# A change to a kernel

A Trainium2 kernel in Tile for eight cores. Each change is traced through the code before it is run; then its result is given, and at the end why.

## The inputs

From the reference program:

~~~python
kernel_name = 'mk_flamingo_gated_d1_seqx_r4_a2100c'
~~~

The reference program's inputs, by name, type and shape, before any split over the cores:

~~~text
x: bfloat16 [32, 128, 512]
ctx_512: bfloat16 [32, 128, 128]
g_xattn: bfloat16 [1]
g_ffn: bfloat16 [1]
L0_ffn_Wr: bfloat16 [512, 7]
L0_ffn_br: bfloat16 [7]
L0_ffn_gate_bias: bfloat16 [7]
L0_ffn_Wup: bfloat16 [7, 512, 512]
L0_ffn_bup: bfloat16 [7, 512]
L0_ffn_Wgate: bfloat16 [7, 512, 512]
L0_ffn_bgate: bfloat16 [7, 512]
L0_ffn_Wdown: bfloat16 [7, 512, 512]
L0_ffn_bdown: bfloat16 [7, 512]
L0_ffn_Wsu: bfloat16 [512, 512]
L0_ffn_bsu: bfloat16 [512]
L0_ffn_Wsg: bfloat16 [512, 512]
L0_ffn_bsg: bfloat16 [512]
L0_ffn_Wsd: bfloat16 [512, 512]
L0_ffn_bsd: bfloat16 [512]
~~~

## The kernel

This version passes the check below. Lines that stand in the diff are not repeated here, as marked.

~~~python
from contextlib import ExitStack
import concourse.bass as bass
import concourse.tile as tile
from concourse import dve_ops, mybir
from concourse.libnrt import PhysicalAddress, logical_to_physical_core_id
from concourse.replica_groups import get_dma_mask_from_physical
F32 = mybir.dt.float32
BF16 = mybir.dt.bfloat16
I32 = mybir.dt.int32
U32 = mybir.dt.uint32
U16 = mybir.dt.uint16
ACTF = mybir.ActivationFunctionType
ALU = mybir.AluOpType
AX = mybir.AxisListType
NB = 4
E = 7
def input_shard_spec():
# ... lines 18 to 39 stand in the diff
    out = outs[0]
    with ExitStack() as st:
        const = st.enter_context(tc.tile_pool(name="const", bufs=1))
        wpool = st.enter_context(tc.tile_pool(name="w", bufs=1))
        small = st.enter_context(tc.tile_pool(name="small", bufs=2))
        psp = st.enter_context(tc.tile_pool(name="psp", bufs=1, space=bass.MemoryType.PSUM))
        work = st.enter_context(tc.tile_pool(name="work", bufs=2))
        def pt(shape, dt, name):
            return psp.tile(shape, dt, name=name, tag="pt", bufs=2)
        def pbig(shape, name):
            return psp.tile(shape, F32, name=name, tag="big", bufs=2)
        def pacc(name):
            return psp.tile([128, 2, 512], F32, name=name, tag="acc", bufs=1)
        call = const.tile([128, NB, 128], BF16, name="call")
        nc.sync.dma_start(out=call[:], in_=ctx[:, :, :].rearrange("b t d -> t b d"))
        xs = []
        for b in range(NB):
            xt = const.tile([128, 512], BF16, name=f"x{b}")
            (nc.scalar if b % 2 == 0 else nc.sync).dma_start(out=xt[:], in_=x[b])
            xs.append(xt)
        gts = const.tile([128, 2], BF16, name="gts")
        rb = const.tile([128, 2, 8], BF16, name="rb")
        nc.gpsimd.memset(rb[:], -1.0e30)
        wr = const.tile([128, 4, 8], BF16, name="wr")
# ... lines 64 to 69 stand in the diff
        nc.sync.dma_start(out=rb[:, 0, 0:E], in_=ins["L0_ffn_br"][:].partition_broadcast(128))
        nc.sync.dma_start(out=rb[:, 1, 0:E], in_=ins["L0_ffn_gate_bias"][:].partition_broadcast(128))
        W = {}
        def load_w(key, ap):
            t = wpool.tile([128, 4, 512], BF16, name=f"w_{key[0]}_{key[1]}")
            nc.sync.dma_start(out=t[:], in_=ap.rearrange("(k p) n -> p k n", p=128))
            W[key] = t
        load_w(("u", 7), ins["L0_ffn_Wsu"][:, :])
        load_w(("g", 7), ins["L0_ffn_Wsg"][:, :])
        load_w(("d", 7), ins["L0_ffn_Wsd"][:, :])
        for e in range(E):
# ... lines 81 to 108 stand in the diff
            nc.gpsimd.memset(t[:], 1.0)
            nc.gpsimd.tensor_copy(t[:, :, 0:16], call[:, b, :].rearrange("p (k d) -> p k d", d=16))
            cp.append(t)
# ... lines 112 to 204 stand in the diff
        posm = [const.tile([128, 2, 8], F32, name=f"posm{g}") for g in range(2)]
# ... lines 206 to 259 stand in the diff
                for k in range(4):
                    nc.tensor.matmul(
# ... lines 262 to 316 stand in the diff
            for eng, nm in ((nc.tensor, "pe"), (nc.scalar, "act"), (nc.vector, "dve")):
                _, (n, n2) = nc.values_load_multi_w_load_instructions(
                    cnts[g][0:1, e, :], engines=[eng.engine], min_val=1, max_val=512,
                    skip_runtime_bounds_check_because=why)
                r = [eng.shape_register((i % 8) * 4 + k) for k in range(3)]
                eng.move_shape(r, [[(1, n)], [(1, n2)], [(1, n), (256, 4)]])
                regs[nm, g, e], regs[nm + "2", g, e], regs[nm + "4", g, e] = r
# ... lines 324 to 330 stand in the diff
                return
            load_regs(i, g, e)
            S = work.tile([128, 2, 256], BF16, name="S", bufs=3)
            for t in range(2):
                nc.gpsimd.tensor_scalar(
                    out=S[:, t, :], in0=iota256[:], scalar1=posm[g][:, t, e : e + 1], scalar2=None, op0=ALU.is_equal)
            ps = pt([128, 512], F32, "pst")
            nc.tensor.matmul(
                ps[:, 0:256], lhsT=sel[:, e, :], rhs=wpT[g][:].rearrange("p t c -> p (t c)"), start=True, stop=True)
            for c in range(2):
                for t in range(2):
                    nc.tensor.matmul(
                        ps[:, 256 + c : 257 + c], lhsT=S[:, t, c * 128 : (c + 1) * 128], rhs=wpb[g][:, t, e : e + 1],
                        start=(t == 0), stop=(t == 1))
            ST = work.tile([128, 2, 256], BF16, name="ST", bufs=5)
# ... lines 346 to 351 stand in the diff
            for m in range(4):
                for t in range(2):
                    nc.tensor.matmul(
                        dyn(px[:, m, :], "pe", g, e), lhsT=xns[g][:, t, m * 128 : (m + 1) * 128],
# ... lines 356 to 361 stand in the diff
            for m in range(4):
                for k in range(4):
                    nc.tensor.matmul(
                        dyn(p[:, m, :], "pe", g, e), lhsT=W[kind, e][:, k, m * 128 : (m + 1) * 128],
                        rhs=dyn(src[:, k, :], "pe", g, e), start=(k == 0), stop=(k == 3))
            return p
        def stage_u(i, g, e):
            s = state[i]
            p = ffn_up(i, g, e, "u", s["x"])
            s["u"] = work.tile([128, 4, 256], BF16, name="u", bufs=3)
            for m in range(4):
# ... lines 373 to 378 stand in the diff
            sg = work.tile([128, 4, 256], BF16, name="sg")
            for m in range(4):
# ... lines 381 to 394 stand in the diff
            accs[g] = pacc(f"acc{g}")
            return True
        accs = {}
        def stage_dn(i, g, e):
            s = state[i]
            gg = s["gg"]
            if e == 7:
                st0 = first(g)
                for t in range(2):
                    for k in range(4):
                        nc.tensor.matmul(
                            accs[g][:, t, :], lhsT=gg[:, k, t * 128 : (t + 1) * 128], rhs=W["d", 7][:, k, :],
                            start=st0 and k == 0, stop=False)
                    nc.tensor.matmul(accs[g][:, t, :], lhsT=wpT[g][:, t, :], rhs=bdn[:], start=False, stop=False)
                return
            y = work.tile([128, 2, 512], BF16, name="y", bufs=3)
            for c in range(2):
                py = pt([128, 512], F32, "py")
                for k in range(4):
                    o, w = py[:], W["d", e][:, k, :]
                    if c:
                        o, w = o.shape_from_register(regs["pe2", g, e]), w.shape_from_register(regs["pe2", g, e])
                    nc.tensor.matmul(
                        o, lhsT=gg[:, k, c * 128 : (c + 1) * 128], rhs=w, start=(k == 0), stop=(k == 3))
                if c == 0:
                    nc.scalar.mul(y[:, 0, :], py[:], s["pr"][:, 0:1])
                else:
                    r = regs["act2", g, e]
                    nc.scalar.activation(
                        y[:, 1, :].shape_from_register(r), py[:].shape_from_register(r), ACTF.Identity, scale=s["pr"][:, 1:2])
            s["y"] = y
        def stage_c(i, g, e, last, cc):
            s = state[i]
            if e == 7:
                return
            st0 = first(g)
            for t in range(2):
                for c in range(2):
                    o, w = accs[g][:, t, :], s["y"][:, c, :]
                    if c:
                        o, w = o.shape_from_register(regs["pe2", g, e]), w.shape_from_register(regs["pe2", g, e])
                    nc.tensor.matmul(
                        o, lhsT=s["ST"][:, c, t * 128 : (t + 1) * 128], rhs=w, start=st0 and c == 0,
                        stop=last and c == 1)
                if last:
                    finish_tile(g, t, cc)
        every = nc.dram_tensor("every", [2, 2, 7, 128, 512], BF16)
        o4 = out[:, :, :].rearrange("(r g b) t h -> g b r t h", g=2, b=2)
        ET = mybir.EngineType
        def finish_tile(g, t, cc):
            res = work.tile([128, 512], BF16, name="res")
            nc.vector.scalar_tensor_tensor(
                out=res[:], in0=accs[g][:, t, :], scalar=tg[:, 1:2], in1=x1s[g][:, t, :], op0=ALU.mult, op1=ALU.add)
            ev = every[g, t]
            recv = cc.sems[2 * g + t]
            for arm in tc.SwitchCoreId([ET.Pool, ET.SP], n=256):
                rank = arm.logical % 8
                base = arm.logical - rank
                if rank:
                    phys = logical_to_physical_core_id(base, arm.node_id_4)
                    pa = PhysicalAddress.from_phys(phys, node_id=arm.node_id_4)
                    mask = get_dma_mask_from_physical(arm.pa.phys, phys)
                    cc.remote_dma(
                        ev[rank - 1], res[:], remote_sem=recv, pid=pa.pnc, routing_id=pa.rid, dma_engine_mask=mask)
                else:
                    if g == 0 and t == 0:
                        cc.wait_entry_barrier(synchronizes=[every[:, :, :, :, :]])
                    n = 0
                    for r in range(1, 8):
                        sp = logical_to_physical_core_id(base + r, arm.node_id_4)
                        n += bin(get_dma_mask_from_physical(sp, arm.pa.phys)).count("1")
# ... lines 466 to 489 stand in the diff
            if i < N:
# ... lines 491 to 496 stand in the diff
            if j >= 0:
                g, e = jobs[j]
# ... lines 499 to 519 stand in the diff
~~~

## The check

Each version is built for the chip and then run in the instruction-level simulator with its race detector on. The run must end, and the outputs must be finite and agree with the reference within bounds. A version can fail by a data race, a semaphore race, a deadlock, NaN or inf, wrong values, a read of memory that it has not written, or a refusal by the build. The simulator fills memory that was never written with NaN and refuses most reads of bytes that still belong to an earlier tile. Tile gives a tile its slot at its first write; tiles of one tag take their slots in the order in which the code first writes them, while other ready work may be reordered; a deadlock over slots is found when the kernel is built.

## Change 1, to the kernel above

~~~diff
--- before.py
+++ after.py
@@ -18,22 +18,34 @@
     ax = ("core_a", "core_b", "hbm")
     return {"x": (ax, None, None), "ctx_512": (ax, None, None)}
 KLIM = 200.0
-def rsqrt(nc, pool, var, n, tag):
+def rsqrt(nc, pool, var, n, tag, res):
     v = pool.tile([128, n], F32, name=f"rs_v{tag}")
     y = pool.tile([128, n], F32, name=f"rs_y{tag}")
     t = pool.tile([128, n], F32, name=f"rs_t{tag}")
+    res.append(y)
     nc.vector.tensor_scalar(out=v[:], in0=var, scalar1=1e-5, scalar2=None, op0=ALU.add)
+    yield
     nc.vector.tensor_scalar(
         out=y[:].bitcast(I32), in0=v[:].bitcast(I32), scalar1=1, scalar2=None, op0=ALU.logical_shift_right
     )
+    yield
     nc.vector.tensor_scalar(
         out=y[:].bitcast(I32), in0=y[:].bitcast(I32), scalar1=-1.0, scalar2=float(0x5F3759DF), op0=ALU.mult, op1=ALU.add
     )
     for _ in range(2):
+        yield
         nc.vector.tensor_tensor(out=t[:], in0=y[:], in1=y[:], op=ALU.mult)
+        yield
         nc.vector.scalar_tensor_tensor(out=t[:], in0=t[:], scalar=-0.5, in1=v[:], op0=ALU.mult, op1=ALU.mult)
+        yield
         nc.vector.scalar_tensor_tensor(out=y[:], in0=t[:], scalar=1.5, in1=y[:], op0=ALU.add, op1=ALU.mult)
-    return y
+    yield
+def drain(*gens):
+    gens = list(gens)
+    while gens:
+        for g in list(gens):
+            if next(g, gens) is gens:
+                gens.remove(g)
 def kernel(tc: tile.TileContext, ins: dict, outs: list) -> None:
     nc = tc.nc
     x, ctx = ins["x"], ins["ctx_512"]
@@ -64,6 +76,7 @@
         bst = const.tile([64, 128], BF16, name="bst")
         bdn = const.tile([16, 512], BF16, name="bdn")
         nc.gpsimd.memset(wr[:], 0.0)
+        nc.gpsimd.memset(bdn[:], 0.0)
         nc.sync.dma_start(out=gts[:, 0:1], in_=ins["g_xattn"][:].partition_broadcast(128))
         nc.sync.dma_start(out=gts[:, 1:2], in_=ins["g_ffn"][:].partition_broadcast(128))
         nc.sync.dma_start(out=wr[:, :, 0:E], in_=ins["L0_ffn_Wr"][:, :].rearrange("(k p) e -> p k e", p=128))
@@ -81,28 +94,12 @@
             load_w(("u", e), ins["L0_ffn_Wup"][e])
             load_w(("g", e), ins["L0_ffn_Wgate"][e])
             load_w(("d", e), ins["L0_ffn_Wdown"][e])
-        def iota(shape, pattern, cm, name, dt=F32, base=0):
-            t = const.tile(shape, dt, name=name)
-            nc.gpsimd.iota(t[:], pattern=pattern, base=base, channel_multiplier=cm, allow_small_or_imprecise_dtypes=True)
-            return t
         onesb = const.tile([128, 256], BF16, name="onesb")
         nc.vector.memset(onesb[:], 1.0)
         ident = const.tile([128, 128], BF16, name="ident")
         nc.gpsimd.affine_select(
             out=ident[:], in_=onesb[:, 0:128], pattern=[[-1, 128]], compare_op=ALU.is_equal, fill=0.0, base=0,
             channel_multiplier=1)
-        ksq = work.tile([128, NB * 128], F32, name="ksq", tag="P")
-        nc.scalar.activation(ksq[:], call[:].rearrange("p b d -> p (b d)"), ACTF.Square)
-        kn = const.tile([128, 32], F32, name="kn")
-        nc.vector.tensor_reduce(out=kn[:], in_=ksq[:].rearrange("p (k d) -> p k d", d=16), axis=AX.X, op=ALU.add)
-        kok = const.tile([128, 32], BF16, name="kok")
-        nc.vector.tensor_scalar(out=kok[:], in0=kn[:], scalar1=KLIM, scalar2=None, op0=ALU.is_le)
-        pf = pt([128, 32], F32, "pf")
-        nc.tensor.matmul(pf[:], lhsT=onesb[:, 0:128], rhs=kok[:], start=True, stop=True)
-        kmin = const.tile([128, 1], F32, name="kmin")
-        nc.vector.tensor_reduce(out=kmin[:], in_=pf[:], axis=AX.X, op=ALU.min)
-        kflag = const.tile([128, 1], I32, name="kflag")
-        nc.vector.tensor_scalar(out=kflag[:], in0=kmin[:], scalar1=127.5, scalar2=None, op0=ALU.is_lt)
         xnp, cp, vvs = [], [], []
         for b in range(NB):
             t = const.tile([128, 8, 32], BF16, name=f"cp{b}")
@@ -112,93 +109,24 @@
             t = const.tile([128, 2, 4, 4, 32], BF16, name=f"xnp{b}")
             (nc.vector if b < 2 else nc.gpsimd).memset(t[:], 0.0)
             xnp.append(t)
-        def ln1_stats(bb, pool, tag):
-            mv = pool.tile([128, len(bb), 2], F32, name=f"mv{tag}")
-            for k, b in enumerate(bb):
-                bs = small.tile([128, 6], F32, name="bs")
-                nc.vector.bn_stats(bs[:], xs[b][:])
-                nc.vector.bn_aggr(mv[:, k, :], bs[:])
-            r = rsqrt(nc, pool, mv[:, :, 1], len(bb), tag)
-            return {b: (mv[:, k, 0:1], r[:, k : k + 1]) for k, b in enumerate(bb)}
-        def ln1(b, dst, stats):
-            for s in range(2):
-                nc.vector.tensor_scalar(
-                    out=dst[:, s, :, :, 0:16].rearrange("p g k d -> p k g d"),
-                    in0=xs[b][:, s * 256 : s * 256 + 256].rearrange("p (k g d) -> p k g d", g=4, d=16),
-                    scalar1=stats[b][0], scalar2=stats[b][1], op0=ALU.subtract, op1=ALU.mult,
-                )
-        def qk_transposes(b, xq):
-            kT = work.tile([128, 2, 128], BF16, name="kT", bufs=4)
-            qT = work.tile([128, 2, 4, 128], BF16, name="qT", bufs=4)
-            pk = pt([128, 2, 128], BF16, "pk")
-            for s in range(2):
-                nc.tensor.transpose(pk[:, s, :], cp[b][:, s * 4 : s * 4 + 4, :].rearrange("p k d -> p (k d)"), ident[:])
-            nc.vector.tensor_copy(kT[:], pk[:])
-            pq = pt([128, 2, 4, 128], BF16, "pq")
-            for s in range(2):
-                for g in range(4):
-                    nc.tensor.transpose(pq[:, s, g, :], xq[:, s, g].rearrange("p k d -> p (k d)"), ident[:])
-            nc.vector.tensor_copy(qT[:], pq[:])
-            return kT, qT
-        flag = nc.values_load(
-            kflag[0:1, 0:1], engines=[mybir.EngineType.PE, mybir.EngineType.DVE], min_val=0, max_val=1,
-            skip_runtime_bounds_check_because="a comparison writes 0 or 1")
-        with tc.If(flag > 0):
-            xq = work.tile([128, 2, 4, 4, 32], BF16, name="xq", tag="P")
-            nc.vector.memset(xq[:], 0.0)
-            slow = ln1_stats(range(NB), small, "s")
-            for b in range(NB):
-                ln1(b, xq, slow)
-                kT, qT = qk_transposes(b, xq)
-                for s in range(2):
-                    mneg = small.tile([128, 4, 4], F32, name="mneg")
-                    for j in range(4):
-                        ps = pt([128, 4, 128], F32, "ps")
-                        for g in range(4):
-                            nc.tensor.matmul(
-                                ps[:, g, :], lhsT=qT[32 * j : 32 * j + 16, s, g, :], rhs=kT[32 * j : 32 * j + 16, s, :],
-                                start=True, stop=True)
-                        nc.vector.tensor_reduce(out=mneg[:, :, j], in_=ps[:], axis=AX.X, op=ALU.max)
-                    nc.vector.tensor_scalar(
-                        out=xnp[b][:, s, :, :, 16], in0=mneg[:], scalar1=-1.0, scalar2=None, op0=ALU.mult)
         tg = const.tile([128, 2], F32, name="tg")
-        nc.scalar.activation(tg[:], gts[:], ACTF.Tanh)
         for b in range(NB):
-            t = const.tile([128, 8, 17], BF16, name=f"vv{b}")
-            nc.gpsimd.memset(t[:], 1.0)
+            vvs.append(const.tile([128, 8, 17], BF16, name=f"vv{b}"))
+            nc.gpsimd.memset(vvs[b][:], 1.0)
+        def make_vv(b):
             nc.gpsimd.tensor_scalar(
-                out=t[:, :, 0:16], in0=call[:, b, :].rearrange("p (k d) -> p k d", d=16), scalar1=tg[:, 0:1],
+                out=vvs[b][:, :, 0:16], in0=call[:, b, :].rearrange("p (k d) -> p k d", d=16), scalar1=tg[:, 0:1],
                 scalar2=None, op0=ALU.mult)
-            vvs.append(t)
         nc.scalar.dma_start(out=bst[0:28, :], in_=ins["L0_ffn_bup"][:, :].rearrange("e (k p) -> (e k) p", p=128))
         nc.scalar.dma_start(out=bst[28:32, :], in_=ins["L0_ffn_bsu"][:].rearrange("(k p) -> k p", p=128))
         nc.scalar.dma_start(out=bst[32:60, :], in_=ins["L0_ffn_bgate"][:, :].rearrange("e (k p) -> (e k) p", p=128))
         nc.scalar.dma_start(out=bst[60:64, :], in_=ins["L0_ffn_bsg"][:].rearrange("(k p) -> k p", p=128))
-        nc.gpsimd.memset(bdn[:], 0.0)
         nc.scalar.dma_start(out=bdn[0:7, :], in_=ins["L0_ffn_bdown"][:, :])
         nc.scalar.dma_start(out=bdn[7:8, :], in_=ins["L0_ffn_bsd"][:].rearrange("(o h) -> o h", o=1))
         ub = const.tile([128, 128], BF16, name="ub")
         bT = const.tile([128, 64], F32, name="bT")
-        iota8 = iota([128, 8], [[1, 8]], 0, "iota8")
-        iota256 = iota([128, 256], [[1, 256]], 0, "iota256", BF16)
-        slot = iota([128, 2], [[128, 2]], 1, "slot")
         sel = const.tile([16, E, 128], BF16, name="sel")
         ggs = [const.tile([128, 4, 256], BF16, name=f"gg{i}") for i in range(3)]
-        def moe_constants():
-            nc.gpsimd.affine_select(
-                out=ub[:], in_=onesb[:, 0:128], pattern=[[1, 128]], compare_op=ALU.is_gt, fill=0.0, base=0,
-                channel_multiplier=-1)
-            nc.vector.scalar_tensor_tensor(
-                out=ub[:], in0=ident[:], scalar=-1024.0, in1=ub[:], op0=ALU.mult, op1=ALU.add)
-            pb = pt([128, 64], BF16, "pb")
-            nc.tensor.transpose(pb[:], bst[:], ident[0:64, 0:64])
-            nc.vector.tensor_copy(bT[:], pb[:])
-            nc.gpsimd.memset(sel[:], 1.0)
-            nc.gpsimd.affine_select(
-                out=sel[:], in_=sel[:], pattern=[[-1, E], [0, 128]], compare_op=ALU.is_equal, fill=0.0, base=-8,
-                channel_multiplier=1)
-            for t in ggs:
-                nc.gpsimd.memset(t[:], 0.0)
         x1s = [const.tile([128, 2, 512], F32, name=f"x1_{g}") for g in range(2)]
         xns = [const.tile([128, 2, 512], BF16, name=f"xn_{g}") for g in range(2)]
         xTs = [const.tile([128, 4, 256], BF16, name=f"xT{g}") for g in range(2)]
@@ -206,54 +134,144 @@
         wpb = [const.tile([128, 2, 16], BF16, name=f"wpb{g}") for g in range(2)]
         wpT = [const.tile([16, 2, 128], BF16, name=f"wpT{g}") for g in range(2)]
         cnts = [const.tile([128, 8, 2], I32, name=f"cnt{g}") for g in range(2)]
-        Ps = {}
-        def scores(b):
-            kT, qT = qks[b]
-            Ps[b] = P = work.tile([128, 8, 512], BF16, name="P", tag="P")
+        dummy = const.tile([128, 1], F32, name="dummy")
+        iota8 = const.tile([128, 8], I32, name="iota8")
+        iota256 = const.tile([128, 256], BF16, name="iota256")
+        slot = const.tile([128, 2], F32, name="slot")
+        def pool_constants():
+            for t, pat, cm in ((iota8, [[1, 8]], 0), (iota256, [[1, 256]], 0), (slot, [[128, 2]], 1)):
+                nc.gpsimd.iota(t[:], pattern=pat, base=0, channel_multiplier=cm, allow_small_or_imprecise_dtypes=True)
+            nc.gpsimd.affine_select(
+                out=ub[:], in_=onesb[:, 0:128], pattern=[[1, 128]], compare_op=ALU.is_gt, fill=0.0, base=0,
+                channel_multiplier=-1)
+            nc.gpsimd.affine_select(
+                out=ub[:], in_=ub[:], pattern=[[1, 128]], compare_op=ALU.not_equal, fill=-1024.0, base=0,
+                channel_multiplier=-1)
+            for g in range(2):
+                nc.gpsimd.memset(wpb[g][:, :, 7:8], 1.0)
+            nc.gpsimd.memset(sel[:], 1.0)
+            nc.gpsimd.affine_select(
+                out=sel[:], in_=sel[:], pattern=[[-1, E], [0, 128]], compare_op=ALU.is_equal, fill=0.0, base=-8,
+                channel_multiplier=1)
+            for t in ggs:
+                nc.gpsimd.memset(t[:], 0.0)
+        mvs = {}
+        rs = {}
+        def bn(b, pool, tag=""):
+            bs = small.tile([128, 6], F32, name="bs", bufs=4)
+            nc.vector.bn_stats(bs[:], xs[b][:])
+            return bs
+        def aggr(b, bs, mv):
+            nc.vector.bn_aggr(mv[:, b % mv.shape[1], :], bs[:])
+        def ln1(b, dst, mv, r, ss=(0, 1)):
+            k = b % mv.shape[1]
+            for s in ss:
+                nc.vector.tensor_scalar(
+                    out=dst[:, s, :, :, 0:16].rearrange("p g k d -> p k g d"),
+                    in0=xs[b][:, s * 256 : s * 256 + 256].rearrange("p (k g d) -> p k g d", g=4, d=16),
+                    scalar1=mv[:, k, 0:1], scalar2=r[:, k : k + 1], op0=ALU.subtract, op1=ALU.mult,
+                )
+        kTs = [const.tile([128, 2, 128], BF16, name=f"kT{b}") for b in range(NB)]
+        qTs = [const.tile([128, 2, 4, 128], BF16, name=f"qT{b}") for b in range(NB)]
+        def k_pe(b):
+            pk = pt([128, 2, 128], BF16, "pk")
             for s in range(2):
-                for jp in range(2):
-                    sc = pbig([128, 2, 512], "sc")
-                    for jj in range(2):
-                        j = jp * 2 + jj
-                        nc.tensor.matmul(
-                            sc[:, jj, :], lhsT=kT[32 * j : 32 * j + 17, s, :],
-                            rhs=qT[32 * j : 32 * j + 17, s].rearrange("p g t -> p (g t)"), start=True, stop=True,
-                        )
-                    k0 = s * 4 + jp * 2
-                    nc.scalar.activation(P[:, k0 : k0 + 2, :], sc[:], ACTF.Exp, scale=0.25)
+                nc.tensor.transpose(pk[:, s, :], cp[b][:, s * 4 : s * 4 + 4, :].rearrange("p k d -> p (k d)"), ident[:])
+            return pk
+        def q_pe(b, xq):
+            pq = pt([128, 2, 4, 128], BF16, "pq")
+            for s in range(2):
+                for g in range(4):
+                    nc.tensor.transpose(pq[:, s, g, :], xq[:, s, g].rearrange("p k d -> p (k d)"), ident[:])
+            return pq
+        def slow_maxima():
+            xq = work.tile([128, 2, 4, 4, 32], BF16, name="xq", tag="P")
+            nc.vector.memset(xq[:], 0.0)
+            mv = small.tile([128, NB, 2], F32, name="mvs")
+            for b in range(NB):
+                aggr(b, bn(b, small), mv)
+            r = []
+            drain(rsqrt(nc, small, mv[:, :, 1], NB, "s", r))
+            for b in range(NB):
+                ln1(b, xq, mv, r[0])
+                pk = k_pe(b)
+                nc.vector.tensor_copy(kTs[b][:], pk[:])
+                pq = q_pe(b, xq)
+                nc.vector.tensor_copy(qTs[b][:], pq[:])
+                for s in range(2):
+                    mneg = small.tile([128, 4, 4], F32, name="mneg")
+                    for j in range(4):
+                        ps = pt([128, 4, 128], F32, "ps")
+                        for g in range(4):
+                            nc.tensor.matmul(
+                                ps[:, g, :], lhsT=qTs[b][32 * j : 32 * j + 16, s, g, :],
+                                rhs=kTs[b][32 * j : 32 * j + 16, s, :], start=True, stop=True)
+                        nc.vector.tensor_reduce(out=mneg[:, :, j], in_=ps[:], axis=AX.X, op=ALU.max)
+                    nc.vector.tensor_scalar(
+                        out=xnp[b][:, s, :, :, 16], in0=mneg[:], scalar1=-1.0, scalar2=None, op0=ALU.mult)
+        Ps = [None] * NB
+        def score(b, q):
+            s, jp = q // 2, q % 2
+            if q == 0:
+                Ps[b] = work.tile([128, 8, 512], BF16, name="P", tag="P")
+            sc = pbig([128, 2, 512], "sc")
+            for jj in range(2):
+                j = jp * 2 + jj
+                nc.tensor.matmul(
+                    sc[:, jj, :], lhsT=kTs[b][32 * j : 32 * j + 17, s, :],
+                    rhs=qTs[b][32 * j : 32 * j + 17, s].rearrange("p g t -> p (g t)"), start=True, stop=True,
+                )
+            k0 = s * 4 + jp * 2
+            nc.scalar.activation(Ps[b][:, k0 : k0 + 2, :], sc[:], ACTF.Exp, scale=0.25)
+        pos_ = {}
         def values(b):
-            P = Ps[b]
-            pa = pacc("po") if b < 2 else pbig([128, 2, 512], "po")
-            po = pa[:, :, 0:272].rearrange("p f (h d) -> p f h d", d=17)
+            pa = pacc("po")
+            pos_[b] = po = pa[:, :, 0:272].rearrange("p f (h d) -> p f h d", d=17)
             for k in range(8):
                 for g in range(4):
                     nc.tensor.matmul(
-                        po[:, k // 4, (k % 4) * 4 + g, :], lhsT=P[:, k, g * 128 : (g + 1) * 128],
+                        po[:, k // 4, (k % 4) * 4 + g, :], lhsT=Ps[b][:, k, g * 128 : (g + 1) * 128],
                         rhs=vvs[b][:, k, :], start=True, stop=True,
                     )
+        aos = {}
+        def g_norm(b):
+            po = pos_[b]
             rec = small.tile([128, 2, 16], F32, name="rec")
             nc.vector.reciprocal(rec[:], po[:, :, :, 16])
-            ao = work.tile([128, 512], F32, name="ao")
+            yield
+            aos[b] = ao = work.tile([128, 512], F32, name="ao")
             nc.vector.tensor_tensor(
                 out=ao[:].rearrange("p (f h d) -> p f h d", f=2, d=16),
                 in0=po[:, :, :, 0:16], in1=rec[:].unsqueeze(3).to_broadcast([128, 2, 16, 16]), op=ALU.mult,
             )
-            (nc.vector if b == 1 else nc.gpsimd).tensor_tensor(out=x1s[b // 2][:, b % 2, :], in0=ao[:], in1=xs[b][:], op=ALU.add)
-        def ln2(b):
+            yield
+        def g_ln2(b, lag=0):
             g, t = b // 2, b % 2
             x1, xT, xn2 = x1s[g][:, t, :], xTs[g], xns[g][:, t, :]
+            (nc.gpsimd if b > 1 else nc.vector).tensor_tensor(out=x1, in0=aos[b][:], in1=xs[b][:], op=ALU.add)
+            for _ in range(1 + lag):
+                yield
             mv2 = small.tile([128, 2], F32, name="mv2")
             bs2 = small.tile([128, 6], F32, name="bs2")
             nc.vector.bn_stats(bs2[:], x1)
+            yield
             nc.vector.bn_aggr(mv2[:], bs2[:])
-            rs2 = rsqrt(nc, small, mv2[:, 1:2], 1, "b")
+            yield
+            r = []
+            yield from rsqrt(nc, small, mv2[:, 1:2], 1, "b", r)
             nc.vector.tensor_scalar(
-                out=xn2, in0=x1, scalar1=mv2[:, 0:1], scalar2=rs2[:], op0=ALU.subtract, op1=ALU.mult)
+                out=xn2, in0=x1, scalar1=mv2[:, 0:1], scalar2=r[0][:], op0=ALU.subtract, op1=ALU.mult)
+            for _ in range(1 + lag):
+                yield
             px = pt([128, 4, 128], BF16, "px")
             for k in range(4):
                 nc.tensor.transpose(px[:, k, :], xn2[:, k * 128 : (k + 1) * 128], ident[:])
+            for _ in range(1 + lag):
+                yield
             nc.vector.tensor_copy(xT[:, :, t * 128 : (t + 1) * 128], px[:])
-        def router(g):
+            for _ in range(1 + lag):
+                yield
+        def g_router(g, lag=0):
             xT = xTs[g]
             pg = pt([128, 2, 8], F32, "pg")
             for t in range(2):
@@ -262,55 +280,79 @@
                         pg[:, t, :], lhsT=xT[:, k, t * 128 : (t + 1) * 128], rhs=wr[:, k, :],
                         start=(k == 0), stop=(k == 3),
                     )
+            for _ in range(1 + lag):
+                yield
             gate = small.tile([128, 2, 8], F32, name="gate")
             bg = small.tile([128, 2, 8], F32, name="bg")
             nc.vector.tensor_tensor(
                 out=gate[:], in0=pg[:], in1=rb[:, 0:1, :].to_broadcast([128, 2, 8]), op=ALU.add)
+            yield
             nc.vector.tensor_tensor(
                 out=bg[:], in0=gate[:], in1=rb[:, 1:2, :].to_broadcast([128, 2, 8]), op=ALU.add)
+            yield
             mx = small.tile([128, 2, 8], F32, name="mx")
             mi = small.tile([128, 2, 8], U32, name="mi")
             for t in range(2):
-                nc.vector.max_with_indices(mx[:, t, :], mi[:, t, :], bg[:, t, :])
-            mif = small.tile([128, 2, 2], F32, name="mif")
-            nc.vector.tensor_copy(mif[:], mi[:, :, 0:2])
+                nc.vector.max(out=mx[:, t, :], in_=bg[:, t, :])
+            yield
+            for t in range(2):
+                nc.vector.max_index(out=mi[:, t, :], in_max=mx[:, t, :], in_values=bg[:, t, :])
+            yield
             oh = small.tile([128, 2, 2, 8], F32, name="oh")
             nc.vector.tensor_tensor(
-                out=oh[:].rearrange("p t i e -> p (t i) e"), in0=iota8[:].unsqueeze(1).to_broadcast([128, 4, 8]),
-                in1=mif[:].rearrange("p t i -> p (t i)").unsqueeze(2).to_broadcast([128, 4, 8]), op=ALU.is_equal,
+                out=oh[:], in0=iota8[:].unsqueeze(1).unsqueeze(1).to_broadcast([128, 2, 2, 8]),
+                in1=mi[:, :, 0:2].bitcast(I32).unsqueeze(3).to_broadcast([128, 2, 2, 8]), op=ALU.is_equal,
             )
+            yield
             M = small.tile([128, 2, 8], BF16, name="M")
             nc.vector.tensor_tensor(out=M[:], in0=oh[:, :, 0, :], in1=oh[:, :, 1, :], op=ALU.add)
+            Mh = small.tile([128, 2, 8], F32, name="Mh")
+            yield
+            nc.vector.tensor_scalar(out=Mh[:], in0=M[:], scalar1=0.5, scalar2=None, op0=ALU.mult)
+            for _ in range(lag):
+                yield
             pp = pt([128, 3, 8], F32, "pp")
-            nc.tensor.matmul(pp[:, 2, :], lhsT=onesb[:, 0:128], rhs=M[:, 0, :], start=True, stop=False)
-            nc.tensor.matmul(pp[:, 2, :], lhsT=onesb[:, 0:128], rhs=M[:, 1, :], start=False, stop=True)
             nc.tensor.matmul(pp[:, 0, :], lhsT=ub[:], rhs=M[:, 0, :], start=True, stop=True)
             nc.tensor.matmul(pp[:, 1, :], lhsT=ub[:], rhs=M[:, 1, :], start=True, stop=False)
             nc.tensor.matmul(pp[:, 1, :], lhsT=onesb[:, 0:128], rhs=M[:, 0, :], start=False, stop=True)
-            big = small.tile([128, 8], F32, name="bigc")
-            nc.vector.tensor_scalar(out=cnts[g][:, :, 0], in0=pp[:, 2, :], scalar1=1.0, scalar2=None, op0=ALU.max)
-            nc.vector.tensor_scalar(
-                out=big[:], in0=pp[:, 2, :], scalar1=128.5, scalar2=511.0, op0=ALU.is_gt, op1=ALU.mult)
-            nc.vector.tensor_scalar(out=cnts[g][:, :, 1], in0=big[:], scalar1=1.0, scalar2=None, op0=ALU.add)
-            nc.vector.tensor_scalar(out=posm[g][:], in0=pp[:, 0:2, :], scalar1=1024.0, scalar2=None, op0=ALU.add)
-            nc.vector.tensor_copy(wpb[g][:, :, 8:16], posm[g][:])
-            Mh = small.tile([128, 2, 8], F32, name="Mh")
-            nc.vector.tensor_scalar(out=Mh[:], in0=M[:], scalar1=0.5, scalar2=None, op0=ALU.mult)
+            nc.tensor.matmul(pp[:, 2, :], lhsT=onesb[:, 0:128], rhs=M[:, 0, :], start=True, stop=False)
+            nc.tensor.matmul(pp[:, 2, :], lhsT=onesb[:, 0:128], rhs=M[:, 1, :], start=False, stop=True)
+            yield
             mg = small.tile([128, 2, 8], F32, name="mg")
             nc.vector.tensor_tensor(out=mg[:], in0=Mh[:], in1=gate[:], op=ALU.mult)
+            yield
             gs = small.tile([128, 2], F32, name="gs")
             nc.vector.tensor_reduce(out=gs[:], in_=mg[:], axis=AX.X, op=ALU.add)
+            for _ in range(1 + lag):
+                yield
+            nc.vector.tensor_scalar(out=posm[g][:], in0=pp[:, 0:2, :], scalar1=1024.0, scalar2=None, op0=ALU.add)
             z = small.tile([128, 2, 8], F32, name="z")
             nc.vector.tensor_tensor(
                 out=z[:], in0=gate[:], in1=gs[:].unsqueeze(2).to_broadcast([128, 2, 8]), op=ALU.subtract)
+            for _ in range(lag):
+                yield
             nc.scalar.activation(z[:], z[:], ACTF.Tanh)
+            yield
+            nc.vector.tensor_scalar(
+                out=wpb[g][:, :, 8:16], in0=pp[:, 0:2, :], scalar1=1024.0, scalar2=None, op0=ALU.add)
+            nc.vector.tensor_scalar(out=cnts[g][:, :, 0], in0=pp[:, 2, :], scalar1=1.0, scalar2=None, op0=ALU.max)
+            bigc = small.tile([128, 8], F32, name="bigc")
+            nc.vector.tensor_scalar(
+                out=bigc[:], in0=pp[:, 2, :], scalar1=128.5, scalar2=511.0, op0=ALU.is_gt, op1=ALU.mult)
+            for _ in range(1 + lag):
+                yield
+            nc.vector.tensor_scalar(out=cnts[g][:, :, 1], in0=bigc[:], scalar1=1.0, scalar2=None, op0=ALU.add)
             nc.vector.scalar_tensor_tensor(
-                out=wpb[g][:, :, 0:8], in0=z[:], scalar=1.0, in1=Mh[:], op0=ALU.add, op1=ALU.mult)
-            nc.vector.memset(wpb[g][:, :, 7:8], 1.0)
+                out=wpb[g][:, :, 0:7], in0=z[:, :, 0:7], scalar=1.0, in1=Mh[:, :, 0:7], op0=ALU.add, op1=ALU.mult)
+            for _ in range(1 + lag):
+                yield
             pw = pt([16, 2, 128], BF16, "pw")
             for t in range(2):
                 nc.tensor.transpose(pw[:, t, :], wpb[g][:, t, :], ident[:])
+            for _ in range(1 + lag):
+                yield
             nc.vector.tensor_copy(wpT[g][:], pw[:])
+            yield
         regs = {}
         def load_regs(i, g, e):
             why = "a count of 256 tokens, at least 1, and one of two constants"
@@ -324,7 +366,14 @@
         def dyn(ap, key, g, e):
             return ap if e == 7 else ap.shape_from_register(regs[key, g, e])
         state = {}
+        background = []
+        def bg(n=1):
+            for _ in range(n):
+                if background and next(background[0], background) is background:
+                    background.pop(0)
         def stage_d(i, g, e):
+            while g and background:
+                bg()
             s = state[i] = {}
             if e == 7:
                 s["x"] = xTs[g]
@@ -346,6 +395,7 @@
             for c in range(2):
                 nc.vector.tensor_scalar(
                     out=ST[:, c, :], in0=ps[:, 0:256], scalar1=slot[:, c : c + 1], scalar2=None, op0=ALU.is_equal)
+                bg()
             pr = small.tile([128, 2], F32, name="pr", bufs=6)
             nc.vector.tensor_copy(pr[:], ps[:, 256:258])
             px = pbig([128, 4, 256], "pxg")
@@ -356,6 +406,7 @@
                         rhs=dyn(S[:, t, :], "pe", g, e), start=(t == 0), stop=(t == 1))
             xg = work.tile([128, 4, 256], BF16, name="xg", bufs=3)
             nc.vector.tensor_copy(dyn(xg[:], "dve4", g, e), dyn(px[:], "dve4", g, e))
+            bg()
             s["x"], s["ST"], s["pr"] = xg, ST, pr
         def ffn_up(i, g, e, kind, src):
             p = pbig([128, 4, 256], "p" + kind)
@@ -373,6 +424,7 @@
                 nc.vector.tensor_scalar(
                     out=dyn(s["u"][:, m, :], "dve", g, e), in0=dyn(p[:, m, :], "dve", g, e),
                     scalar1=bT[:, e * 4 + m : e * 4 + m + 1], scalar2=None, op0=ALU.add)
+                bg()
         def stage_g(i, g, e):
             s = state[i]
             p = ffn_up(i, g, e, "g", s["u"])
@@ -381,14 +433,19 @@
                 nc.scalar.activation(
                     dyn(sg[:, m, :], "act", g, e), dyn(p[:, m, :], "act", g, e), ACTF.Silu,
                     bias=bT[:, 32 + e * 4 + m : 33 + e * 4 + m])
+            s["sg"] = sg
+        def stage_m(i, g, e):
+            s = state[i]
+            sg = s["sg"]
             s["gg"] = gg = ggs[i % 3]
-            if e == 7:
-                nc.vector.tensor_tensor(out=gg[:], in0=sg[:], in1=s["u"][:], op=ALU.mult)
-            else:
-                for m in range(4):
+            for m in range(4):
+                if e == 7:
+                    nc.vector.tensor_tensor(out=gg[:, m, :], in0=sg[:, m, :], in1=s["u"][:, m, :], op=ALU.mult)
+                else:
                     nc.vector.custom_op(
                         dve_ops.TENSOR_TENSOR_REDUCE, out=dyn(gg[:, m, :], "dve", g, e),
                         in0=dyn(sg[:, m, :], "dve", g, e), in1=dyn(s["u"][:, m, :], "dve", g, e), s0=0.0, s1=1.0)
+                bg()
         def first(g):
             if g in accs:
                 return False
@@ -466,24 +523,6 @@
                     nc.sync.dma_start(out=o4[g, t, 0], in_=res[:])
                     cc.wait_inc(recv, n, acquire=[ev])
                     nc.sync.dma_start(out=o4[g, t, 1:8], in_=ev)
-        qks = {}
-        stats = {}
-        def qk(bb):
-            stats.update(ln1_stats(bb, const, f"a{bb[0]}"))
-            for b in bb:
-                ln1(b, xnp[b], stats)
-                qks[b] = qk_transposes(b, xnp[b])
-        qk((0, 1))
-        scores(0)
-        scores(1)
-        for b in range(2):
-            values(b)
-            ln2(b)
-        qk((2, 3))
-        scores(2)
-        moe_constants()
-        router(0)
-        scores(3)
         jobs = [(0, 7)] + [(0, e) for e in range(E)] + [(1, 0), (1, 7)] + [(1, e) for e in range(1, E)]
         N = len(jobs)
         def step(i):
@@ -491,6 +530,8 @@
                 stage_g(i, *jobs[i])
             if i - 1 < N:
                 stage_dn(i - 1, *jobs[i - 1])
+            if i < N:
+                stage_m(i, *jobs[i])
             if i + 1 < N:
                 stage_u(i + 1, *jobs[i + 1])
             j = i - 2
@@ -499,21 +540,125 @@
                 stage_c(j, g, e, j + 1 == N or jobs[j + 1][0] != g, cc)
             if i + 2 < N:
                 stage_d(i + 2, *jobs[i + 2])
+        def attention_phase():
+            nc.scalar.activation(dummy[:], onesb[:, 0:1], ACTF.Exp)
+            mvA = const.tile([128, 2, 2], F32, name="mvA")
+            mvB = const.tile([128, 2, 2], F32, name="mvB")
+            ksq = work.tile([128, NB * 128], F32, name="ksq", tag="P")
+            nc.scalar.activation(ksq[:], call[:].rearrange("p b d -> p (b d)"), ACTF.Square)
+            nc.scalar.activation(tg[:], gts[:], ACTF.Tanh)
+            bs0 = bn(0, small)
+            kn = const.tile([128, 32], F32, name="kn")
+            nc.vector.tensor_reduce(out=kn[:], in_=ksq[:].rearrange("p (k d) -> p k d", d=16), axis=AX.X, op=ALU.add)
+            aggr(0, bs0, mvA)
+            kok = const.tile([128, 32], BF16, name="kok")
+            nc.vector.tensor_scalar(out=kok[:], in0=kn[:], scalar1=KLIM, scalar2=None, op0=ALU.is_le)
+            bs1 = bn(1, small)
+            pf = pt([128, 32], F32, "pf")
+            nc.tensor.matmul(pf[:], lhsT=onesb[:, 0:128], rhs=kok[:], start=True, stop=True)
+            kmin = const.tile([128, 1], F32, name="kmin")
+            nc.vector.tensor_reduce(out=kmin[:], in_=pf[:], axis=AX.X, op=ALU.min)
+            aggr(1, bs1, mvA)
+            kflag = const.tile([128, 1], I32, name="kflag")
+            nc.vector.tensor_scalar(out=kflag[:], in0=kmin[:], scalar1=127.5, scalar2=None, op0=ALU.is_lt)
+            flag = nc.values_load(
+                kflag[0:1, 0:1], engines=[ET.PE, ET.DVE], min_val=0, max_val=1,
+                skip_runtime_bounds_check_because="a comparison writes 0 or 1")
+            with tc.If(flag > 0):
+                slow_maxima()
+            for b in range(NB):
+                make_vv(b)
+            pool_constants()
+            rA, rB = [], []
+            pk0, pk1 = k_pe(0), k_pe(1)
+            def g_kT():
+                nc.vector.tensor_copy(kTs[0][:], pk0[:])
+                yield
+                yield
+                nc.vector.tensor_copy(kTs[1][:], pk1[:])
+            drain(rsqrt(nc, const, mvA[:, :, 1], 2, "A", rA), g_kT())
+            ln1(0, xnp[0], mvA, rA[0])
+            pq0 = q_pe(0, xnp[0])
+            ln1(1, xnp[1], mvA, rA[0])
+            nc.vector.tensor_copy(qTs[0][:, 0], pq0[:, 0])
+            score(0, 0)
+            score(0, 1)
+            nc.vector.tensor_copy(qTs[0][:, 1], pq0[:, 1])
+            pq1 = q_pe(1, xnp[1])
+            bs2 = bn(2, small)
+            score(0, 2)
+            score(0, 3)
+            nc.vector.tensor_copy(qTs[1][:], pq1[:])
+            bs3 = bn(3, small)
+            aggr(2, bs2, mvB)
+            aggr(3, bs3, mvB)
+            pk2, pk3 = k_pe(2), k_pe(3)
+            def g_kT2():
+                yield
+                nc.vector.tensor_copy(kTs[2][:], pk2[:])
+                yield
+                yield
+                nc.vector.tensor_copy(kTs[3][:], pk3[:])
+            score(1, 0)
+            drain(rsqrt(nc, const, mvB[:, :, 1], 2, "B", rB), g_kT2())
+            ln1(2, xnp[2], mvB, rB[0])
+            pq2 = q_pe(2, xnp[2])
+            ln1(3, xnp[3], mvB, rB[0])
+            nc.vector.tensor_copy(qTs[2][:], pq2[:])
+            score(1, 1)
+            values(0)
+            pq3 = q_pe(3, xnp[3])
+            nc.vector.tensor_copy(qTs[3][:], pq3[:])
+            drain(g_norm(0))
+            score(1, 2)
+            score(1, 3)
+            pb = pt([128, 64], BF16, "pb")
+            nc.tensor.transpose(pb[:], bst[:], ident[0:64, 0:64])
+            l0 = g_ln2(0)
+            for _ in range(4):
+                next(l0)
+            nc.vector.tensor_copy(bT[:], pb[:])
+            score(2, 0)
+            score(2, 1)
+            values(1)
+            def b1():
+                yield from g_norm(1)
+                yield from g_ln2(1)
+            drain(b1(), l0)
+            score(2, 2)
+            score(2, 3)
+            score(3, 0)
+            score(3, 1)
         with tc.collective(
             replica_groups=[list(range(8))], shared_outs=[every[:, :, :, :, :]], sems=4
         ) as cc:
             with tc.manual_schedule(engines={ET.PE, ET.Activation, ET.DVE}):
+                attention_phase()
+                values(2)
+                r0 = g_router(0)
+                next(r0)
+                score(3, 2)
+                score(3, 3)
+                nc.scalar.activation(dummy[:], onesb[:, 0:1], ACTF.Silu)
+                def tail_b():
+                    gens = [g_ln2(2, 3), g_ln2(3, 3)]
+                    while gens:
+                        for x in list(gens):
+                            if next(x, gens) is gens:
+                                gens.remove(x)
+                        yield
+                    yield from g_router(1, 3)
+                drain(g_norm(2))
+                values(3)
                 stage_d(0, *jobs[0])
+                drain(r0)
+                drain(g_norm(3))
+                background.append(tail_b())
                 stage_u(0, *jobs[0])
                 stage_g(0, *jobs[0])
                 stage_d(1, *jobs[1])
+                stage_m(0, *jobs[0])
                 stage_u(1, *jobs[1])
                 stage_d(2, *jobs[2])
-                step(1)
-            for b in range(2, NB):
-                values(b)
-                ln2(b)
-            router(1)
-            with tc.manual_schedule(engines={ET.PE, ET.Activation, ET.DVE}):
-                for i in range(2, N + 2):
+                for i in range(1, N + 2):
                     step(i)
~~~

### Trace

1. Hunks in order.
- `rsqrt` becomes a generator that returns its tile through `res`; `drain` round-robins generators.
- The `bdn` memset moves up. `iota`, the key-norm block, the old attention functions, the If block and `moe_constants` go.
- `make_vv`, `pool_constants`, `slow_maxima`, `score`, `g_norm` and `g_ln2` arrive. `kTs`/`qTs` are const tiles; `po` always uses tag `acc` (1 buffer).
- `g_router` is a generator: split max and index, int32 comparison, column 7 of `wpb` set on Pool.
- `background`/`bg()` are called from `stage_d` (3), `stage_u` (4) and `stage_m` (4). `stage_m` is split from `stage_g`.
- The schedule runs `attention_phase` and all steps in one manual block over PE, Activation and DVE, inside the collective.

2. PSUM space. `pt` is 2 buffers of one bank, `big` 2 of two banks, `acc` 1 of two: 2+4+2 = 8. `pq` is 2·4·128 bf16 = 2 KiB, one bank. No new tag appears, so the total stands at 8 banks.

3. Could the single `acc` buffer block? Code order: `values(0)`, `drain(g_norm(0))`, `values(1)`, `drain(b1(), l0)`, `values(2)`, `drain(g_norm(2))`, `values(3)`, `drain(g_norm(3))`, then `pacc(f"acc{g}")` from `stage_dn(0)` in step 1. Both reads of `po` (reciprocal and multiply) lie in `g_norm`, always before the next writer. For group 1, jobs 8 and 9 are (1,0) and (1,7). Step 9 runs `stage_dn(8)`, which takes no acc, then `stage_c(7)` with `finish_tile`; step 10 runs `stage_dn(9)`, which takes acc1. No PE wait depends on a later DVE instruction that itself needs PE.

4. `pt` in the attention phase. Sequence: pf, (slow-path tiles), pk0, pk1, pq0, pq1, pk2, pk3, pq2, pq3, pb, px0, px1, pg. Each needs the tile two back to be free.
- pq0 follows the `kTs[0]` copy and pq1 the `kTs[1]` copy, both in the first drain.
- pk2 follows both halves of `qTs[0]`; pk3 follows `qTs[1]`.
- pq2 and pq3 follow the copies in `g_kT2`.
- pb follows the `qTs[2]` copy; px0 follows `qTs[3]`; px1 follows `nc.vector.tensor_copy(bT[:], pb[:])`, which stands before `drain(b1(), l0)`.
Every release is issued earlier in code, so this part closes.

5. Tag `P` (2 buffers): ksq, xq, P0, P1, P2, P3. P2 is first written in `score(2, 0)`, after `values(0)`; P3 in `score(3, 0)`, after `values(1)`. The exp waits on PE work earlier in PE order. Tag `big` has one exp per score as its reader, issued at once. Closed.

6. The serious question: does the background deadlock over `pt`? If px2 and px3 hold both slots while a later `pst` must be read by DVE before the px copy, PE and DVE wait on each other. Counting `bg` calls with lag 3:
- 1–4: x1 add and waits; 5 bn_stats; 6 aggr; 7–15 the rsqrt parts; 16 xn2; 20 both px; 24 both copies; 28 both generators end.
- Router: 29 pg; 33 gate; 38 M; 39 Mh; 42 pp; 48 posm and z; 51 tanh; 52 last reads of pp; 56 wpb; 60 pw; 64 wpT; 65 end.

7. Placement of those numbers. `stage_u(0)` 1–4; `stage_d(1)` 5–7; `stage_m(0)` 8–11; `stage_u(1)` 12–15; `stage_d(2)` 16–18. Step 1: `stage_dn(0)` has e = 7 and uses no py; `stage_m(1)` 19–22, `stage_u(2)` 23–26, `stage_d(3)` 27–29. The px pair lives from 20 to 24, between `pst` of job 2 and `pst` of job 3, with only `big` matmuls between. No circular wait arises there.

8. pg at 29 follows the last read of `pst` of job 3. Step 2: `stage_dn(1)` takes py0 and py1 while pg is live. At worst py1 waits for gate at 33, in `stage_m(2)` (30–33). DVE there needs only silu of `stage_g(2)`, which precedes the py work on both PE and Activation. DVE therefore reaches 33, and the wait ends.

9. Continuing: `stage_u(3)` 34–37, `stage_d(4)` 38–40. Step 3: `stage_m(3)` 41–44 (pp at 42), `stage_u(4)` 45–48, `stage_d(5)` 49–51. Here `pst` needs one slot beside pp; it has the one py1 released through Activation. Step 4: py1 of `stage_dn(3)` may wait for pp, freed at 52, the first call of `stage_m(4)`, behind silu already issued. Then `stage_u(5)` 56–59 and `stage_d(6)` 60–62: pw at 60 sits beside the live `pst`, two tiles in two slots. Step 5: py1 may wait for 64 in `stage_m(5)` (63–65), which again needs only silu(5). The background ends in step 5; job 8, the first of group 1, is dispatched in step 6, so `posm[1]`, `cnts[1]` and `wpT[1]` exist by then, and `while g and background` guards it anyway.

10. Other slots. `ao` has 2 buffers: `aos[2]` needs the read of `aos[0]` in l0, already issued; likewise `aos[3]`. `mv2`, `bs2` and the `rs_*b` tiles have at most two live at once. `sg` is written and read within one step. `ggs[i % 3]` at `stage_m(i)` differs from the one `stage_dn(i-1)` reads. ST spans jobs i−2 to i+2 within a step, has five buffers, and `stage_c` stands before `stage_d`.

11. Is any value lost? `ub`: 1 where c > p, then −1024 where c − p = 0, equal to the old sum. `wpb` columns: 7 by Pool memset, 8:16 from PSUM + 1024, 0:7 from z; all 16 precede `pw`. `make_vv` follows the write of `tg`. `bdn` is zeroed before its DMAs. `iota8` int32 against `mi` bitcast to I32 compares indices 0–7, exact, since the Trainium skill states VectorE converts integers to fp32, exact below 2^24. The `oh` patterns have three free dimensions, as many as the skill gives for that instruction.

12. Accumulation: in `pp` each slice's pair of matmuls is now contiguous, so one start does not clear bits of an open group; the skill says `first_mm` clears the whole bank's bits × the quadrants written. `pg` groups also finish one by one. Pool touches only SBUF: the x1 add reads `aos`, not PSUM.

13. Names. `bg` inside `g_router` is a local tile, while the stages use the kernel's function. `ET` is assigned before `attention_phase` runs. `r[0]` exists after the first `next` of `rsqrt`. `slow_maxima` uses only PE and DVE, matching the flag's engines. Whether the builder objects to an If inside a manual block is not shown by the printed lines.

14. Weighing. No fault was found. The riskiest access is py1 in `stage_dn` waiting on a background pg, pp or pw; it closes because `stage_m(i)` needs only silu from the earlier `stage_g(i)`. Remaining doubt lies in builder behaviour around the If and the integer compare. The forecast is a pass.

Verdict before the run: it passes the check (chance of passing: 77 in 100).

### Result

The version passed the check.

## Why change 1 passed

A near version read memory that it had not written, or went out of bounds:

~~~text
concourse.bass_interp.WorkerFailure: Worker process crashed during simulation: 1 (exit code 1), 2 (exit code 1), 3 (exit code 1), 4 (exit code 1), 5 (exit code 1), 6 (exit code 1), 7 (exit code 1), 8 (exit code 1)
Worker 1 raised RuntimeError: Attempt to read data for sbuf tensor wpT1_236 (id: 72) accessed memory that's uninitialized
(The other workers' errors are in this exception's `raised`, and on stderr.)
~~~

From that version to this one:

~~~diff
--- before.py
+++ after.py
@@ -373,4 +373,6 @@
                     background.pop(0)
         def stage_d(i, g, e):
+            while g and background:
+                bg()
             s = state[i] = {}
             if e == 7:
@@ -639,19 +641,18 @@
                 score(3, 3)
                 nc.scalar.activation(dummy[:], onesb[:, 0:1], ACTF.Silu)
-                def b2():
-                    yield from g_norm(2)
-                    values(3)
-                    yield from g_ln2(2)
-                def b3():
-                    yield from g_norm(3)
-                    yield from g_ln2(3, 3)
-                    yield from g_router(1, 4)
-                b2_ = b2()
-                for _ in range(3):
-                    next(b2_)
+                def tail_b():
+                    gens = [g_ln2(2, 3), g_ln2(3, 3)]
+                    while gens:
+                        for x in list(gens):
+                            if next(x, gens) is gens:
+                                gens.remove(x)
+                        yield
+                    yield from g_router(1, 3)
+                drain(g_norm(2))
+                values(3)
                 stage_d(0, *jobs[0])
                 drain(r0)
-                background.append(b2_)
-                background.append(b3())
+                drain(g_norm(3))
+                background.append(tail_b())
                 stage_u(0, *jobs[0])
                 stage_g(0, *jobs[0])
~~~

Job 8, `(1, 0)`, is the first to read group 1's routing. Its `stage_d` in step 6 uses `wpT[g]` as matmul operand before the `bg()` calls of its `for c` loop. `wpT[1]` is written only by the background generator, so the write must be emitted before that read. Program order in the code decides this.

Before `stage_d(8)` there are 81 `bg()` calls: 18 ahead of step 1, 11 in each of steps 1 to 5, and 8 in step 6. `tail_b` advances both `g_ln2(.., 3)` together and runs `g_router(1, 3)`. It writes `wpT[1]` at call 64 and ends at 65. `while g and background:` would finish any remainder; by this count it finds none.

The near version queued `b2_` and `b3()` one after the other, with `g_router(1, 4)`. There `b2_` ends at call 15, `pg` falls at 45, `posm` at 67, the second `cnts` column at 77, `pw` at 82 and the `wpT` copy at 87. So job 8 found `posm` and `cnts` written but not `wpT[1]`, which fits the message naming `wpT1_236` as uninitialized. The message does not name the reading instruction; by this count the `sel` matmul in job 8's `stage_d` is the only read of `wpT[1]` emitted before its write, since the other readers, `stage_d` of jobs 10 to 15 and `stage_dn` of job 9, come in step 8 or later. Either changed piece would suffice by count; each alone was not run.

On a chip. No chip run of this version is shown, and a pass in the simulator leaves that open.

The trace in hindsight. The forecast was right. Step 9 decided it: the background ends in step 5 and job 8 is dispatched in step 6; the recount gives 65 calls needed against 81 available. The step 6 call numbers hold on recount. Step 12 says each pair in `pp` is "now contiguous"; the old order, two for slice 2, one for slice 0, two for slice 1, was contiguous already. Step 14 ranked py1's slot wait first, although the near version failed at `wpT[1]`, which step 9 had closed. The run settles the doubts of steps 13 and 14: the build accepts the If inside the manual block, and the int32 compare gives values within the check's bounds. The trace named no second fault.

To carry over. When a producer is cut into a generator advanced a fixed number of times by other stages, count the advances it needs up to each write against those made before the first reader, or check for a drain ahead of that reader.
